# A change to a kernel

A Trainium2 kernel in raw Bass. Each change is traced through the code before it is run; then its result is given, and at the end why.

## The inputs

From the reference program:

~~~python
kernel_name = 'mk_gnn_resnorm_d4_gnn_r64_59b76c'
~~~

The reference program's inputs, by name, type and shape:

~~~text
x: float32 [10000, 512]
src: int32 [5000]
dst: int32 [5000]
L0_gnn_W1: float32 [512, 512]
L0_gnn_b1: float32 [512]
L0_gnn_W2: float32 [512, 512]
L0_gnn_b2: float32 [512]
L1_gnn_W_l: float32 [512, 512]
L1_gnn_b_l: float32 [512]
L1_gnn_W_r: float32 [512, 512]
L1_gnn_gamma: float32 [512]
L1_gnn_beta: float32 [512]
L2_gnn_W1: float32 [512, 1024]
L2_gnn_a_src1: float32 [4, 256]
L2_gnn_a_dst1: float32 [4, 256]
L2_gnn_b1: float32 [1024]
L2_gnn_W2: float32 [1024, 1024]
L2_gnn_a_src2: float32 [4, 256]
L2_gnn_a_dst2: float32 [4, 256]
L2_gnn_b2: float32 [1024]
L2_gnn_Wfc: float32 [1024, 512]
L2_gnn_bfc: float32 [512]
L3_gnn_W: float32 [512, 512]
L3_gnn_b: float32 [512]
L3_gnn_gamma: float32 [512]
L3_gnn_beta: float32 [512]
~~~

## The kernel

This version passes the check below. Parts that the changes do not touch are left out, as marked.

~~~python
from contextlib import ExitStack
import concourse.bass as bass
from concourse import mybir
F32 = mybir.dt.float32
F16 = mybir.dt.float16
I32 = mybir.dt.int32
ALU = mybir.AluOpType
ACT = mybir.ActivationFunctionType
AX = mybir.AxisListType
ds = bass.ds
P = 128
D = 512
HC = 1024
HEADS = 4
C = HC // HEADS
S = 4
# ... lines 17 to 22 left out
W_SCALE = 256.0
# ... lines 24 to 27 left out
CARRY_IN = (0, 96)
CARRY_OUT = (96, 0)
W_GIN1, W_GIN2, W_SAGE_L, W_SAGE_R, W_GAT1, W_GAT2, W_FC, W_GCN = 0, 1, 2, 3, 4, 6, 10, 12
UNITS = 13
# ... lines 32 to 37 stand in the diff
        self.edges = edges
        self.groups = -(-nodes // (2 * GROUP)) * 2
        self.padded = self.groups * GROUP
        self.sent = self.padded - 1
        self.edge_cols = -(-(edges + 1) // P)
        self.edge_rows = self.edge_cols * P
        self.tiles = -(-edges // (4 * EDGES)) * 4
# ... lines 45 to 48 left out
class Signal:
    def __init__(self, sem, base):
        self.sem, self.base = sem, base
    def at(self, n):
        return self.base + n
class Signals:
    def __init__(self, nc, ctx):
        self.nc, self.ctx, self.sems, self.total, self.raised = nc, ctx, {}, {}, []
    def take(self, name, total, software=False):
        if name not in self.sems:
            self.sems[name] = self.ctx.enter_context(self.nc.semaphore(name))
            self.total[name] = 0 if software else 1
            if not software:
                self.raised.append(self.sems[name])
        s = Signal(self.sems[name], self.total[name])
        self.total[name] += total
        return s
    def raise_all(self, eng, which):
        for sem in self.raised[which::5]:
            eng.sem_inc(sem, 1)
    def pair(self, name, total, software=False):
        return [self.take(f"{name}{u}", total, software) for u in range(2)]
    def four(self, name, total, software=False):
        return [self.take(f"{name}{v}", total, software) for v in range(4)]
class Steps:
    def __init__(self, sig):
        self.sig, self.first, self.n = sig, 0, 0
    def begin(self, first):
        self.first, self.n = first, 0
    def mark(self, ins):
        ins.then_inc(self.sig.sem, 1)
        self.n += 1
        return self.sig.at(self.first + self.n)
def settle(eng, kn):
    eng.sem_inc(kn.passed, 1)
# ... lines 84 to 90 left out
def following(i, u):
    return i + u, 1 - u
def in_quads(eng, n, body):
    if n > 4:
        with eng.Fori(0, n // 4 - 1) as i:
            for v in range(4):
                body(i, v, 4)
    for v in range(4):
        body(n // 4 - 1, v, 3 - v)
def after(i, v, by):
    return i + (v + by) // 4, (v + by) % 4
def in_two(i, v):
    return i * 2 + v // 2, v % 2
class Kernel:
    def __init__(self, nc, ctx, dims, dram):
        self.nc, self.ctx, self.d, self.dram = nc, ctx, dims, dram
        self.sig = Signals(nc, ctx)
        self.stages = []
# ... lines 109 to 112 left out
        def sb(name, shape, dt):
            return ctx.enter_context(nc.sbuf_tensor(name, shape, dt))
        self.ident = sb("ident", [P, P], F32)
        self.ones = sb("ones", [P, P], F32)
        self.w_hi = sb("w_hi", [P, UNITS, 4 * D], F16)
        self.w_lo = sb("w_lo", [P, UNITS, 4 * D], F16)
        self.wa_hi = sb("wa_hi", [P, 12, 2 * HEADS], F16)
# ... lines 120 to 124 left out
        self.same = sb("same", [P, d.tiles * P], F16)
        self.dst_f = sb("dst_f", [P, d.tiles], F32)
        self.src_i = sb("src_i", [P, d.tiles], I32)
        self.dst_i = sb("dst_i", [P, d.tiles], I32)
# ... lines 129 to 134 stand in the diff
        self.bn_shift = sb("bn_shift", [P, 4], F32)
        self.bn_stats = sb("bn_stats", [P, 4, 2 * 6 * (d.groups // 2)], F32)
        self.minus_half = sb("minus_half", [P, d.tiles], F32)
        self.eps = sb("eps", [P, S], F32)
        self.bank = [ctx.enter_context(nc.psum_tensor(f"bank{n}", [P, D], F32)) for n in range(8)]
    def weights(self, lo, unit, k, n, width):
        w = self.w_lo if lo else self.w_hi
        per = 4 * D // width
        at = (k % per) * width + n * D
        return w[:, unit + k // per, at:at + D]
    def buffer(self, mem, name, shape, dt):
        self.buffers += 1
        return mem.enter_context(self.nc.sbuf_tensor(f"{name}_{self.buffers}", shape, dt))
    def add(self, stage):
        self.stages.append(stage)
    def run(self):
        nc = self.nc
        meet = self.meet
# ... lines 153 to 160 stand in the diff
                if which in stage:
                    stage[which](eng)
                eng.drain().then_inc(meet, 1)
                eng.wait_ge(meet, 5 * (n + 2))
# ... lines 165 to 179 left out
def split_product(pe, out, stationary, moving, chunks):
    for k in range(chunks):
        s_hi, s_lo = stationary(k)
        m_hi, m_lo = moving(k)
        last = k == chunks - 1
        pe.matmul(out, s_lo, m_hi, start=(k == 0), stop=False)
# ... lines 186 to 260 stand in the diff
        g = nc.gpsimd
        g.memset(blank[:, 0:HC], 0.0)
        a = st.mark(g.memset(kn.ones[:], 1.0))
        st.mark(g.memset(kn.ident[:], 0.0))
        g.memset(kn.eps[:], EPS)
# ... lines 266 to 286 stand in the diff
            pool.indirect_dma_start(dram["sorted"], bass.IndirectOffsetOnAxis(ap=place[:, j:j + 1], axis=0),
                                    pairs[:, j, :], None)\
                .then_inc((sorted_first[j] if j < 2 else sorted_out).sem, 16)
        pool.wait_ge(sorted_out.sem, sorted_out.at(16 * (J - 1)))
# ... lines 291 to 358 stand in the diff
    mem = ExitStack()
    def sb(name, shape, dt):
        return kn.buffer(mem, name, shape, dt)
# ... lines 362 to 364 left out
    spread = [sb(f"spread{u}", [P, P], F32) for u in range(2)]
    same_f = [sb(f"same_f{u}", [P, P], F32) for u in range(2)]
    one = [sb(f"one{u}", [P, 1], F32) for u in range(2)]
# ... lines 368 to 373 stand in the diff
    row_done = kn.sig.pair("row_done", T // 2)
    same_done = kn.sig.pair("same_done", T // 2)
    same_f_done = kn.sig.pair("same_f_done", T // 2)
# ... lines 377 to 383 stand in the diff
    def sync(sp):
        sp.dma_start(rec[1:96], rows(1, 95, EDGES, T)).then_inc(rec_in.sem, 16)
        sp.dma_start(rec[97:128], rows(96, 31, EDGES, T)).then_inc(rec_in.sem, 16)
        for u in range(2):
            for p, first in ((CARRY_IN[u], u * EDGES), (CARRY_OUT[u], (u + 1) * EDGES)):
                sp.dma_start(rec[p:p + 1, u:T:2, :], rows(first, 1, 2 * EDGES, T // 2)).then_inc(rec_in.sem, 16)
    def vector(dve):
        v = nc.vector
        dve.wait_ge(rec_in.sem, rec_in.at(16 * 6))
        v.tensor_copy(kn.dst_f[:], rec[:, :, 1]).then_inc(cols.sem, 1)
# ... lines 394 to 397 left out
        v.tensor_tensor(equal_next[:], kn.dst_f[:], next_f[:], ALU.is_equal).then_inc(cols.sem, 1)
        dve.wait_ge(cols.sem, cols.at(5))
        v.scalar_tensor_tensor(out=kn.final_i[:], in0=equal_next[:], scalar=float(FAR), in1=kn.dst_f[:],
                               op0=ALU.mult, op1=ALU.add).then_inc(cols.sem, 1)
        dve.wait_ge(cols.sem, cols.at(6))
        for u in range(2):
            v.memset(kn.final_i[CARRY_IN[u]:CARRY_IN[u] + 1, u:T:2], FAR).then_inc(cols.sem, 1)
        for u in range(2):
# ... lines 406 to 443 stand in the diff
    AHEAD = 3
    mem = ExitStack()
    def several(n, name, shape, dt):
        return [kn.buffer(mem, f"{name}{u}", shape, dt) for u in range(n)]
    rows = several(4, "e_rows", [P, D], F32)
    gather_at = several(4, "e_gather_at", [P, 1], I32)
    lhs = several(2, "e_lhs", [P, P], F32)
    out = several(2, "e_out", [P, D], F32)
    final_at = several(2, "e_final_at", [P, 1], I32)
    total = [kn.bank[u] for u in range(2)]
# ... lines 454 to 456 left out
    lhs_ready = pair("lhs_ready", H)
    carried = pair("carried", H)
    summed = pair("summed", H)
    evacuated = pair("evacuated", H)
    start = take("start", 1)
    def gpsimd(pool):
        g = nc.gpsimd
        def gather(i, v, n):
            j, u = in_two(i, v)
            if not (isinstance(i, int) and i == 0):
                pool.wait_ge(summed[u].sem, summed[u].at(j - 1))
            g.tensor_copy(gather_at[v][:], kn.src_i[:, ds(i * 4 + v, 1)]).then_inc(indexed.sem, 1)
# ... lines 469 to 474 left out
        def tile(i, v, left):
            t = i * 4 + v
            j, u = in_two(i, v)
            n = t + 1 + AHEAD + t if left >= AHEAD else T + t
            if left >= AHEAD:
                gather(*after(i, v, AHEAD), n)
            pool.wait_ge(scattered[u].sem, scattered[u].at(j * 16))
            g.tensor_copy(final_at[u][:], kn.final_i[:, ds(t, 1)]).then_inc(indexed.sem, 1)
            pool.wait_ge(indexed.sem, indexed.at(n + 1))
            pool.wait_ge(evacuated[u].sem, evacuated[u].at(j + 1))
            settle(pool, kn)
            pool.indirect_dma_start(dram["sum"], bass.IndirectOffsetOnAxis(ap=final_at[u][:], axis=0),
                                    out[u][:], None, bounds_check=d.nodes - 1, oob_is_err=False)\
                .then_inc(scattered[u].sem, 16)
        for v in range(AHEAD):
            gather(0, v, v + 1)
        in_quads(pool, T, tile)
# ... lines 492 to 523 stand in the diff
            j, u = in_two(i, v)
            pe.wait_ge(lhs_ready[u].sem, lhs_ready[u].at(j + 1))
            pe.wait_ge(carried[u].sem, carried[u].at(j + 1))
            pe.wait_ge(evacuated[u].sem, evacuated[u].at(j))
            pe.matmul(total[u][:], lhs[u][:], rows[v][:], start=True, stop=True).then_inc(summed[u].sem, 1)
        in_quads(pe, T, tile)
    mem.close()
    return {"gpsimd": gpsimd, "vector": vector, "scalar": scalar, "tensor": tensor}
def degree_stage(kn):
    nc, d, dram, take = kn.nc, kn.d, kn.dram, kn.sig.take
    T = d.tiles
# ... lines 535 to 541 stand in the diff
                .then_inc(dinv_out.sem, 16)
        pool.wait_ge(dinv_out.sem, dinv_out.at(16 * T))
        for t in range(T):
            pool.indirect_dma_start(kn.src_dinv[:, t:t + 1], None, dram["dinv"],
                                    bass.IndirectOffsetOnAxis(ap=kn.src_i[:, t:t + 1], axis=0),
                                    bounds_check=d.padded - 1, oob_is_err=False).then_inc(dinv_in.sem, 16)
        pool.wait_ge(dinv_in.sem, dinv_in.at(16 * T))
        for u in range(2):
            nc.gpsimd.memset(kn.src_dinv[CARRY_IN[u]:CARRY_IN[u] + 1, u:T:2], 1.0).then_inc(fixed.sem, 1)
        pool.wait_ge(fixed.sem, fixed.at(2))
    return {"gpsimd": gpsimd}
def edge_attention_stage(kn, rows_dram, logits_dram):
    nc, d, dram, take, pair, four = kn.nc, kn.d, kn.dram, kn.sig.take, kn.sig.pair, kn.sig.four
    T, H, Q = d.tiles, d.tiles // 2, d.tiles // 4
    AHEAD = 3
    mem = ExitStack()
# ... lines 558 to 561 left out
    K = HEADS
# ... lines 563 to 568 left out
    spread = two("a_spread", [P, K, P], F32)
# ... lines 570 to 574 left out
    lhs = two("a_lhs", [P, K, P], F32)
# ... lines 576 to 580 left out
    total = [[kn.bank[2 * u], kn.bank[2 * u + 1]] for u in range(2)]
    row_ps = [kn.bank[4 + u][:].rearrange("p (h q) -> p h q", h=K) for u in range(2)]
# ... lines 583 to 592 left out
    row_done = pair("row_done", H)
    shift_ready = pair("shift_ready", H)
    weighed = pair("weighed", H)
    lhs_ready = pair("lhs_ready", H)
    den_done = pair("den_done", H)
    summed = pair("summed", H)
# ... lines 599 to 602 left out
    def gpsimd(pool):
        g = nc.gpsimd
        def gather(i, v, n):
            t = i * 4 + v
            j, u = in_two(i, v)
            if not (isinstance(i, int) and i == 0):
                pool.wait_ge(summed[u].sem, summed[u].at(j - 1))
            g.tensor_copy(gather_at[v][:], kn.src_i[:, ds(t, 1)]).then_inc(indexed.sem, 1)
            g.tensor_copy(dst_at[v][:], kn.dst_i[:, ds(t, 1)]).then_inc(indexed.sem, 1)
# ... lines 612 to 620 left out
        def tile(i, v, left):
            t = i * 4 + v
            j, u = in_two(i, v)
            n = (t + 1 + AHEAD) * 2 + t if left >= AHEAD else 2 * T + t
            if left >= AHEAD:
                gather(*after(i, v, AHEAD), n)
            pool.wait_ge(scattered[u].sem, scattered[u].at(j * 16))
            g.tensor_copy(final_at[u][:], kn.final_i[:, ds(t, 1)]).then_inc(indexed.sem, 1)
            pool.wait_ge(indexed.sem, indexed.at(n + 1))
            pool.wait_ge(evacuated[u].sem, evacuated[u].at(j + 1))
            settle(pool, kn)
            pool.indirect_dma_start(dram["sum_gat"], bass.IndirectOffsetOnAxis(ap=final_at[u][:], axis=0),
                                    out[u][:], None, bounds_check=d.nodes - 1, oob_is_err=False)\
                .then_inc(scattered[u].sem, 16)
# ... lines 635 to 639 left out
    def vector(dve):
        v = nc.vector
        v.memset(total[1][0][0:1, :], 0.0).then_inc(start.sem, 1)
# ... lines 643 to 714 left out
    def scalar(act):
# ... lines 716 to 721 left out
        def tile(i, v, left):
# ... lines 723 to 733 left out
            for h in range(K):
                ins = act.activation(out[u][:, h * C:(h + 1) * C],
                                     total[u][h // 2][:, (h % 2) * C:(h % 2 + 1) * C], ACT.Copy,
                                     scale=rden[u][:, h:h + 1])
# ... lines 738 to 768 left out
        self.kn, self.nc, n = kn, kn.nc, kn.d.groups
# ... lines 770 to 793 left out
def gin_stage(kn):
    nc, d, dram, take, pair = kn.nc, kn.d, kn.dram, kn.sig.take, kn.sig.pair
    G, H = d.groups, d.groups // 2
    mem = ExitStack()
# ... lines 798 to 815 left out
    hi_done = take("hi_done", 4 * G)
    lo_done = take("lo_done", 4 * G)
# ... lines 818 to 821 left out
    prod = take("prod", S * G)
# ... lines 823 to 825 left out
    def sync(sp):
        def load(i, u):
            sp.wait_ge(rows_out[u].sem, rows_out[u].at(i * S))
            sp.dma_start(x[u][:], node_rows(dram["x"], i, u)).then_inc(x_in[u].sem, 16)
            sp.wait_ge(stored[u].sem, stored[u].at(i * 16))
            sp.dma_start(z[u][:], node_rows(dram["sum"], i, u)).then_inc(sum_in[u].sem, 16)
        def group(i, u, last):
            if not last:
                load(*following(i, u))
            sp.wait_ge(rows_out[u].sem, rows_out[u].at(i * S + S))
            sp.dma_start(node_rows(dram["x1"], i, u), z[u][:]).then_inc(stored[u].sem, 16)
        load(0, 0)
        in_pairs(sp, G, group)
        for u in range(2):
            sp.wait_ge(stored[u].sem, stored[u].at(16 * H))
    def gpsimd(pool):
        def group(i, u, last):
            pool.wait_ge(z_ready[u].sem, z_ready[u].at(i * S + S))
            nc.gpsimd.tensor_tensor(x[u][:], x[u][:], kn.gin_b2[:].unsqueeze(1).broadcast_to([P, S, D]), ALU.add)\
                .then_inc(x_ready[u].sem, 1)
            norm.pool(pool, i * 2 + u)
        in_pairs(pool, G, group)
# ... lines 848 to 880 left out
    def scalar(act):
# ... lines 882 to 886 left out
        def group(i, u, last):
            g = i * 2 + u
            for m in range(4):
# ... lines 890 to 893 left out
                act.activation(r_f[m % 2][:], mm[m][:], ACT.Relu, scale=GIN_UNSCALE * GIN_SCALE,
                               bias=kn.vec_scaled[:, V_GIN_B1 + m:V_GIN_B1 + m + 1]).then_inc(r_done.sem, 1)
# ... lines 896 to 934 left out
def linear_stage(kn, layer):
    nc, d, dram, take, pair = kn.nc, kn.d, kn.dram, kn.sig.take, kn.sig.pair
    G, H = d.groups, d.groups // 2
    sage = layer == "sage"
    chunks = 8 if sage else 4
    unit = W_SAGE_L if sage else W_GCN
    bias = V_SAGE_B if sage else V_GCN_B
    x_dram = dram["x1"] if sage else dram["x3"]
    mem = ExitStack()
# ... lines 944 to 958 left out
    hi_done = take("hi_done", chunks * G)
    lo_done = take("lo_done", chunks * G)
# ... lines 961 to 968 left out
            sp.dma_start(z[u][:], node_rows(dram["sum"], i, u)).then_inc(sum_in[u].sem, 16)
# ... lines 970 to 1072 left out
    nc, take = kn.nc, kn.sig.take
    mem = ExitStack()
# ... lines 1075 to 1078 left out
    def vector(dve):
        v = nc.vector
        for m in range(4):
            v.bn_aggr(mv[:, m, :], kn.bn_stats[:, m, :]).then_inc(steps.sem, 1)
        dve.wait_ge(steps.sem, steps.at(6))
        v.tensor_tensor(kn.bn_scale[:], rstd[:], kn.vec[:, gamma:gamma + 4], ALU.mult).then_inc(steps.sem, 1)
        dve.wait_ge(steps.sem, steps.at(7))
        v.tensor_tensor(neg[:], mv[:, :, 0], kn.bn_scale[:], ALU.mult).then_inc(steps.sem, 1)
        dve.wait_ge(steps.sem, steps.at(8))
        v.tensor_tensor(kn.bn_shift[:], kn.vec[:, beta:beta + 4], neg[:], ALU.subtract).then_inc(steps.sem, 1)
    def gpsimd(pool):
        g = nc.gpsimd
        pool.wait_ge(steps.sem, steps.at(4))
        g.tensor_scalar(rstd[:], mv[:, :, 1], EPS, None, ALU.add).then_inc(steps.sem, 1)
        pool.wait_ge(steps.sem, steps.at(5))
        g.tensor_tensor(rstd[:], rstd[:], kn.minus_half[:, 0:1].broadcast_to([P, 4]), ALU.pow).then_inc(steps.sem, 1)
    mem.close()
    return {"vector": vector, "gpsimd": gpsimd}
def batch_norm_stage(kn, layer):
    nc, d, dram, take, pair = kn.nc, kn.d, kn.dram, kn.sig.take, kn.sig.pair
    G, H = d.groups, d.groups // 2
    sage = layer == "sage"
    func = ACT.Relu if sage else ACT.Gelu
    x_dram, out_dram = (dram["x1"], dram["x2"]) if sage else (dram["x3"], dram["out"])
    K = HEADS
    mem = ExitStack()
# ... lines 1105 to 1113 left out
        wide = two("b_wide", [P, HC], F32)
# ... lines 1115 to 1128 left out
    hi_done = take("hi_done", 4 * G if sage else 0)
    lo_done = take("lo_done", 4 * G if sage else 0)
    prod = take("prod", 2 * S * G if sage else 0)
# ... lines 1132 to 1166 left out
    def gpsimd(pool):
        in_pairs(pool, G, lambda i, u, last: norm.pool(pool, i * 2 + u))
# ... lines 1169 to 1214 left out
    def scalar(act):
        def apply(i, u):
            act.wait_ge(h_in[u].sem, h_in[u].at(i * 16 + 16))
            for m in range(4):
                act.activation(h[u][:, m, :], h[u][:, m, :], func, scale=kn.bn_scale[:, m:m + 1],
                               bias=kn.bn_shift[:, m:m + 1]).then_inc(f_done[u].sem, 1)
# ... lines 1221 to 1297 left out
def gat_stage(kn, layer):
    nc, d, dram, take, pair = kn.nc, kn.d, kn.dram, kn.sig.take, kn.sig.pair
    G, H = d.groups, d.groups // 2
    first = layer == 1
    K = HEADS
    CH = HC // P
    bias = V_GAT1_B if first else V_GAT2_B
# ... lines 1305 to 1307 left out
    mem = ExitStack()
# ... lines 1309 to 1315 left out
    if first:
        wide = two("t_wide", [P, HC], F32)
# ... lines 1318 to 1331 left out
    prod = take("prod", products * G)
# ... lines 1333 to 1344 left out
    def ahead(i):
        return not (isinstance(i, int) and i == H - 1)
# ... lines 1347 to 1406 left out
    def vector(dve):
        v = nc.vector
        def combine(i, u):
            dve.wait_ge(sum_in[u].sem, sum_in[u].at(i * 16 + 16))
            for s in range(S):
                w = h_in[s % 2]
                dve.wait_ge(w.sem, w.at(i * 64 + u * 32 + (s // 2) * 16 + 16))
                for h in range(K):
                    cols = slice(h * C, (h + 1) * C)
                    ins = v.scalar_tensor_tensor(out=z[u][:, s, cols], in0=hrow[s % 2][:, cols],
# ... lines 1417 to 1419 left out
        def group(i, u, last):
# ... lines 1421 to 1423 left out
            if first:
                dve.wait_ge(al_stored[u].sem, al_stored[u].at(i * 16))
                for s in range(S):
                    dve.wait_ge(al_prod.sem, al_prod.at(g * S + s + 1))
                    v.tensor_scalar(al[u][:, s, :], al_ps, UNSCALE, None, ALU.mult).then_inc(al_done.sem, 1)
                return
            dve.wait_ge(x_ready.sem, x_ready.at(g + 1))
            for s in range(S):
                dve.wait_ge(prod.sem, prod.at(g * S + s + 1))
                v.scalar_tensor_tensor(out=x[:, s, :], in0=mm[s][:], scalar=UNSCALE, in1=x[:, s, :],
                                       op0=ALU.mult, op1=ALU.add).then_inc(y_done.sem, 1)
# ... lines 1435 to 1440 left out
    def scalar(act):
        def parts(i, u, chunks):
            g = i * 2 + u
            for k in chunks:
                act.wait_ge(turned[u].sem, turned[u].at(i * CH + k + 1))
                act.wait_ge(r_lo_done.sem, r_lo_done.at(g * CH + (k - 1 if k >= 2 else 0)))
                act.activation(r_f[k % 2][:], tp[k % 2][:], ACT.Relu, scale=A_SCALE,
                               bias=kn.vec_scaled[:, bias + k:bias + k + 1]).then_inc(r_done.sem, 1)
                act.wait_ge(r_done.sem, r_done.at(g * CH + k + 1))
                act.copy(r_hi[:, u, k, :], r_f[k % 2][:]).then_inc(r_hi_done.sem, 1)
        def group(i, u, last):
            g = i * 2 + u
            for n in range(products):
                if first:
                    s, half = divmod(n, 2)
                    w = wide_stored[s % 2]
                    act.wait_ge(w.sem, w.at(g * 32 + (s // 2) * 16))
                    act.wait_ge(prod.sem, prod.at(g * products + n + 1))
# ... lines 1459 to 1464 left out
    def tensor(pe):
# ... lines 1466 to 1473 left out
        def group(i, u, last):
            g = i * 2 + u
            pe.wait_ge(r_lo_done.sem, r_lo_done.at(g * CH + CH))
            for n in range(products):
                s, half = divmod(n, 2) if first else (n, 0)
                split = lambda k: (r_hi[:, u, k, s * P:(s + 1) * P], r_lo[:, u, k, s * P:(s + 1) * P])
                unit, width = (W_GAT2, HC) if first else (W_FC, D)
# ... lines 1481 to 1484 left out
                split_product(pe, mm[half if first else s][:], split,
                              lambda k: (kn.weights(False, unit, k, half, width),
                                         kn.weights(True, unit, k, half, width)), CH).then_inc(prod.sem, 1)
# ... lines 1488 to 1498 left out
def graph_layers_kernel(nc, nodes, edges, io):
    d = Dims(nodes, edges)
    dram = dict(io)
    def scratch(name, shape, dt=F32):
        dram[name] = nc.dram_tensor(name, shape, dt, kind="Internal").ap()
# ... lines 1504 to 1509 left out
    for name in ("h1", "h2"):
        scratch(name, (d.padded, HC))
    for name in ("al1", "al2"):
        scratch(name, (d.padded, 2 * HEADS))
    scratch("h", (4, P, d.padded))
    with ExitStack() as ctx:
# ... lines 1516 to 1526 stand in the diff
        kn.add(gat_stage(kn, 1))
        kn.add(edge_attention_stage(kn, dram["h2"], dram["al2"]))
        kn.add(gat_stage(kn, 2))
        kn.add(edge_sum_stage(kn, dram["x3"], kn.src_dinv, ones))
# ... lines 1531 to 1534 left out
def lay_out(inputs, d):
# ... lines 1536 to 1542 left out
    def unit(w):
        k, n = w.shape
        per = 4 * D // n
        return w.reshape(k // P // per, per, P, n).transpose(0, 2, 1, 3).reshape(-1, P, 4 * D)
    weights = [np.asarray(inputs["L0_gnn_W1"]), np.asarray(inputs["L0_gnn_W2"]),
# ... lines 1548 to 1553 left out
    attention = np.stack([np.stack([np.asarray(inputs[f"L2_gnn_a_src{n}"]).reshape(-1),
# ... lines 1555 to 1581 left out
~~~

## The check

Each version is built for the chip and then run in the instruction-level simulator with its race detector on. The run must end, and the outputs must be finite and agree with the reference within bounds. A version can fail by a data race, a semaphore race, a deadlock, NaN or inf, wrong values, a read of memory that it has not written, or a refusal by the build. The simulator fills memory that was never written with NaN and refuses most reads of bytes that still belong to an earlier tile. The race detector takes semaphore waits and drains, with what follows from them, as order. Queue order serves between TensorE's matmuls and transposes, except in the row-tile case below; on another engine it does not order a compute instruction's write after an earlier compute instruction's read, whatever the distance. It also counts as data races, when nothing orders them, two engines on one PSUM bank and 32-partition quadrant, reads included; two matmuls from different row tiles of one tiling mode into one bank and quadrant; and two Pool instructions in which different Q7 cores both read or both write the same 16 partitions, the cores being counted from each operand's start partition. A wait on an engine's compute instruction covers its earlier compute instructions. Most reads of SBUF or PSUM bytes last written under another tensor's name are refused, padding included.

## Change 1, to the kernel above

~~~diff
--- before.py
+++ after.py
@@ -32,6 +32,7 @@
 V_GIN_B1, V_SAGE_B, V_SAGE_G, V_SAGE_BETA, V_GAT1_B, V_GAT2_B, V_GCN_B, V_GCN_G, V_GCN_BETA = (
     0, 4, 8, 12, 16, 24, 32, 36, 40)
 VECTORS = 44
+ENGINES = ("sync", "gpsimd", "scalar", "vector", "tensor")
 class Dims:
     def __init__(self, nodes, edges):
         self.nodes = nodes
@@ -129,6 +130,7 @@
         self.final_i = sb("final_i", [P, d.tiles], I32)
         self.count = sb("count", [P, d.tiles], F32)
         self.mean_scale = sb("mean_scale", [P, d.tiles], F32)
+        self.degree = sb("degree", [P, d.tiles], F32)
         self.dinv = sb("dinv_sb", [P, d.tiles], F32)
         self.src_dinv = sb("src_dinv", [P, d.tiles], F32)
         self.bn_scale = sb("bn_scale", [P, 4], F32)
@@ -153,8 +155,7 @@
         block = self.ctx.enter_context(nc.Block())
         stages = self.stages
         def program(eng, which):
-            names = ("sync", "gpsimd", "scalar", "vector", "tensor")
-            self.sig.raise_all(eng, names.index(which))
+            self.sig.raise_all(eng, ENGINES.index(which))
             eng.drain().then_inc(meet, 1)
             eng.wait_ge(meet, 5)
             for n, stage in enumerate(stages):
@@ -186,75 +187,68 @@
         pe.matmul(out, s_hi, m_lo, start=False, stop=False)
         mm = pe.matmul(out, s_hi, m_hi, start=False, stop=last)
     return mm
+def together(*stages):
+    def programs(which):
+        def run(eng):
+            for stage in stages:
+                if which in stage:
+                    stage[which](eng)
+        return run
+    return {which: programs(which) for which in ENGINES}
 def setup_stage(kn):
     nc, d, dram, take = kn.nc, kn.d, kn.dram, kn.sig.take
     J = d.edge_cols
+    JV = -(-J * 3 // 7)
     mem = ExitStack()
     def sb(name, shape, dt):
         return kn.buffer(mem, name, shape, dt)
     blank = sb("blank", [P, HC + HEADS], F32)
     dst_row = sb("dst_row", [P, J * P], I32)
     key_row = sb("key_row", [P, J * P], F32)
-    junk = dst_row[:, 0:J * P // 2].bitcast(F16)
+    junk = [dst_row[:, u * (J * P // 2):(u + 1) * (J * P // 2)].bitcast(F16) for u in range(2)]
     pairs = sb("pairs", [P, J, 2], I32)
     key_col = sb("key_col", [P, J], F32)
+    key_half = sb("key_half", [P, J], F32)
     j_col = sb("j_col", [P, J], F32)
     before = sb("before", [P, P], F32)
     junk2 = sb("junk2", [P, P], F16)
     less = sb("less", [P, J], F32)
     tied = sb("tied", [P, J], F32)
+    signs = sb("signs", [P, J], F32)
     place = sb("place", [P, J], I32)
-    stage_w = [sb(f"stage_w{u}", [P, 4 * D], F32) for u in range(2)]
-    a_rows = sb("a_rows", [P, 2, HC], F32)
-    prod = sb("prod", [P, HC], F32)
-    wa = sb("wa", [P, 12, 2 * HEADS], F32)
     sentinel = sb("sentinel", [1, 2], I32)
     small_in = take("small_in", 16 * 3)
     dst_in = take("dst_in", 16)
     pairs_in = take("pairs_in", 16)
-    a_in = [take(f"a_in{n}", 16) for n in range(2)]
-    zeroed = take("zeroed", 16 * (2 * d.groups + 1))
     blank_ready = take("blank_ready", 1)
+    zeroed = take("zeroed", 16 * (d.groups + 1))
+    kn.wide_zeroed = take("wide_zeroed", 16 * d.groups)
     pool_steps = Steps(take("pool_steps", 10))
-    w_in = [take("w_in0", 16 * 7), take("w_in1", 16 * 6)]
-    w_hi_done = take("w_hi_done", UNITS)
-    w_done = take("w_done", UNITS)
-    wa_read = take("wa_read", 6 * 2 * 2 + 1)
-    wa_steps = take("wa_steps", 12 * 4 + 2)
-    order = take("order", 2 * J + 6)
+    order = take("order", JV + J + 7)
+    sign_steps = take("sign_steps", J - JV)
     vec_done = take("vec_done", 2)
     sorted_out = take("sorted_out", 16 * (J - 1), software=True)
     sorted_first = kn.sig.pair("scattered", 16, software=True)
-    gat_units = list(range(W_GAT1, W_FC))
     def sync(sp):
         sp.dma_start(dst_row[:], dram["dst"].partition_broadcast(P)).then_inc(dst_in.sem, 16)
         sp.dma_start(pairs[:], dram["edges"]).then_inc(pairs_in.sem, 16)
         sp.dma_start(kn.vec[:], dram["vectors"]).then_inc(small_in.sem, 16)
         sp.dma_start(kn.gin_b2[:], dram["gin_b2"].partition_broadcast(P)).then_inc(small_in.sem, 16)
         sp.dma_start(kn.fc_b[:], dram["fc_b"].partition_broadcast(P)).then_inc(small_in.sem, 16)
-        for n in range(2):
-            if n == 1:
-                sp.wait_ge(wa_read.sem, wa_read.at(4 * 2))
-            sp.dma_start(a_rows[:], dram["attention"][n].partition_broadcast(P)).then_inc(a_in[n].sem, 16)
-            for unit in (range(0, 6) if n == 0 else range(6, UNITS)):
-                if unit >= 2:
-                    sp.wait_ge(w_done.sem, w_done.at(unit - 1))
-                    done = sum(2 * 2 for g in gat_units if g <= unit - 2)
-                    if done:
-                        sp.wait_ge(wa_read.sem, wa_read.at(done))
-                sp.dma_start(stage_w[unit % 2][:], dram["weights"][unit]).then_inc(w_in[unit % 2].sem, 16)
         sp.wait_ge(blank_ready.sem, blank_ready.at(1))
         rows = d.padded // P
         per = rows // d.groups
         wide = dram["sum_gat"].rearrange("(p r) c -> p r c", r=rows)
         thin = dram["sum"].rearrange("(p r) c -> p r c", r=rows)
         for g in range(d.groups):
-            sp.dma_start(wide[:, g * per:(g + 1) * per, :],
-                         blank[:].unsqueeze(1).broadcast_to([P, per, HC + HEADS])).then_inc(zeroed.sem, 16)
             sp.dma_start(thin[:, g * per:(g + 1) * per, :],
                          blank[:, 0:D].unsqueeze(1).broadcast_to([P, per, D])).then_inc(zeroed.sem, 16)
         sp.dma_start(dram["dinv"].rearrange("(p r) c -> p (r c)", p=P), kn.ones[:, 0:rows]).then_inc(zeroed.sem, 16)
-        sp.wait_ge(zeroed.sem, zeroed.at(16 * (2 * d.groups + 1)))
+        for g in range(d.groups):
+            sp.dma_start(wide[:, g * per:(g + 1) * per, :],
+                         blank[:].unsqueeze(1).broadcast_to([P, per, HC + HEADS])).then_inc(kn.wide_zeroed.sem, 16)
+        sp.wait_ge(zeroed.sem, zeroed.at(16 * (d.groups + 1)))
+        sp.wait_ge(kn.wide_zeroed.sem, kn.wide_zeroed.at(16 * d.groups))
     def gpsimd(pool):
         st = pool_steps
         st.begin(0)
@@ -266,21 +260,21 @@
         b = st.mark(g.memset(kn.minus_half[:], -0.5))
         pool.wait_ge(st.sig.sem, a)
         g.memset(blank[:, HC:], 1.0).then_inc(blank_ready.sem, 1)
-        pool.wait_ge(st.sig.sem, b)
-        st.mark(g.affine_select(out=kn.ident[:], in_=kn.ident[:], compare_op=ALU.not_equal, fill=1.0,
-                                base=0, pattern=[[-1, P]], channel_multiplier=1))
-        st.mark(g.affine_select(out=before[:], in_=kn.ones[:], compare_op=ALU.is_gt, fill=0.0,
-                                base=0, pattern=[[-1, P]], channel_multiplier=1))
         st.mark(g.iota(key_row[:].rearrange("p (j q) -> p j q", q=P), [[1, J], [0, P]], base=0,
                        channel_multiplier=0, allow_small_or_imprecise_dtypes=True))
         st.mark(g.iota(j_col[:], [[1, J]], base=0, channel_multiplier=0,
                        allow_small_or_imprecise_dtypes=True))
+        st.mark(g.affine_select(out=before[:], in_=kn.ones[:], compare_op=ALU.is_gt, fill=0.0,
+                                base=0, pattern=[[-1, P]], channel_multiplier=1))
+        pool.wait_ge(st.sig.sem, b)
+        st.mark(g.affine_select(out=kn.ident[:], in_=kn.ident[:], compare_op=ALU.not_equal, fill=1.0,
+                                base=0, pattern=[[-1, P]], channel_multiplier=1))
         st.mark(g.memset(sentinel[:, 0:1], 0))
         st.mark(g.memset(sentinel[:, 1:2], d.sent))
         n = st.mark(g.memset(kn.src_dinv[:], 1.0))
         pool.wait_ge(st.sig.sem, n)
         pool.dma_start(dram["sorted"][0:1, :], sentinel[:]).then_inc(sorted_out.sem, 16)
-        pool.wait_ge(order.sem, order.at(2 * J + 6))
+        pool.wait_ge(order.sem, order.at(JV + J + 7))
         pool.wait_ge(small_in.sem, small_in.at(48))
         pool.wait_ge(pairs_in.sem, pairs_in.at(16))
         for j in range(J):
@@ -291,68 +285,125 @@
         for first in sorted_first:
             pool.wait_ge(first.sem, first.at(16))
     def scalar(act):
-        for unit in range(UNITS):
-            act.wait_ge(w_in[unit % 2].sem, w_in[unit % 2].at(16 * (unit // 2 + 1)))
-            act.activation(kn.w_hi[:, unit, :], stage_w[unit % 2][:], ACT.Copy, scale=W_SCALE)\
-               .then_inc(w_hi_done.sem, 1)
+        act.wait_ge(order.sem, order.at(3))
+        with act.Fori(0, J - JV) as j:
+            act.wait_ge(sign_steps.sem, sign_steps.at(j))
+            act.activation(junk[1], key_row[:], ACT.Sign, scale=-1.0, bias=key_half[:, ds(j + JV, 1)],
+                           accum_out=signs[:, ds(j + JV, 1)]).then_inc(sign_steps.sem, 1)
         act.wait_ge(small_in.sem, small_in.at(48))
         act.mul(kn.vec_scaled[:, 0:V_GIN_B1 + 4], kn.vec[:, 0:V_GIN_B1 + 4], GIN_SCALE).then_inc(vec_done.sem, 1)
         act.mul(kn.vec_scaled[:, V_GIN_B1 + 4:], kn.vec[:, V_GIN_B1 + 4:], A_SCALE).then_inc(vec_done.sem, 1)
     def vector(dve):
         v = nc.vector
-        dve.wait_ge(pool_steps.sig.sem, pool_steps.sig.at(10))
+        dve.wait_ge(pool_steps.sig.sem, pool_steps.sig.at(6))
         dve.wait_ge(dst_in.sem, dst_in.at(16))
         dve.wait_ge(pairs_in.sem, pairs_in.at(16))
-        dve.wait_ge(small_in.sem, small_in.at(48))
         v.scalar_tensor_tensor(out=key_row[:], in0=dst_row[:], scalar=float(J), in1=key_row[:],
                                op0=ALU.mult, op1=ALU.add).then_inc(order.sem, 1)
         v.scalar_tensor_tensor(out=key_col[:], in0=pairs[:, :, 1], scalar=float(J), in1=j_col[:],
                                op0=ALU.mult, op1=ALU.add).then_inc(order.sem, 1)
-        with dve.Fori(0, J) as j:
-            dve.wait_ge(order.sem, order.at(j * 2 + 2))
-            v.tensor_scalar(junk, key_row[:], key_col[:, ds(j, 1)], None, ALU.is_lt, ALU.add,
-                            accum_out=less[:, ds(j, 1)]).then_inc(order.sem, 1)
+        dve.wait_ge(order.sem, order.at(2))
+        v.tensor_scalar(key_half[:], key_col[:], -0.5, None, ALU.add).then_inc(order.sem, 1)
+        def ties(j):
             v.scalar_tensor_tensor(out=junk2[:], in0=key_row[:, ds(j * P, P)], scalar=key_col[:, ds(j, 1)],
                                    in1=before[:], op0=ALU.is_equal, op1=ALU.mult,
                                    accum_out=tied[:, ds(j, 1)]).then_inc(order.sem, 1)
-        dve.wait_ge(order.sem, order.at(2 * J + 2))
+        with dve.Fori(0, JV) as j:
+            dve.wait_ge(order.sem, order.at(j * 2 + 3))
+            v.tensor_scalar(junk[0], key_row[:], key_col[:, ds(j, 1)], None, ALU.is_lt, ALU.add,
+                            accum_out=less[:, ds(j, 1)]).then_inc(order.sem, 1)
+            ties(j)
+        with dve.Fori(0, J - JV) as j:
+            dve.wait_ge(order.sem, order.at(j + 2 * JV + 3))
+            ties(j + JV)
+        dve.wait_ge(sign_steps.sem, sign_steps.at(J - JV))
+        dve.wait_ge(order.sem, order.at(JV + J + 3))
+        v.tensor_scalar(less[:, JV:], signs[:, JV:], float(J * P), 0.5, ALU.add, ALU.mult).then_inc(order.sem, 1)
+        dve.wait_ge(order.sem, order.at(JV + J + 4))
         v.tensor_tensor(less[:], less[:], tied[:], ALU.add).then_inc(order.sem, 1)
-        dve.wait_ge(order.sem, order.at(2 * J + 3))
-        v.tensor_scalar(less[:], less[:], 1.0, None, ALU.add).then_inc(order.sem, 1)
-        dve.wait_ge(order.sem, order.at(2 * J + 4))
-        v.tensor_copy(place[:], less[:]).then_inc(order.sem, 2)
-        n = 0
-        for unit in range(UNITS):
-            dve.wait_ge(w_in[unit % 2].sem, w_in[unit % 2].at(16 * (unit // 2 + 1)))
-            dve.wait_ge(w_hi_done.sem, w_hi_done.at(unit + 1))
-            v.scalar_tensor_tensor(out=kn.w_lo[:, unit, :], in0=stage_w[unit % 2][:], scalar=W_SCALE,
+        dve.wait_ge(order.sem, order.at(JV + J + 5))
+        v.tensor_scalar(place[:], less[:], 1.0, None, ALU.add).then_inc(order.sem, 2)
+        v.memset(kn.bn_stats[:], 0.0)
+    mem.close()
+    return {"sync": sync, "gpsimd": gpsimd, "scalar": scalar, "vector": vector}
+def plain_weights(kn, mem):
+    nc, dram, take = kn.nc, kn.dram, kn.sig.take
+    units = [n for n in range(UNITS) if not W_GAT1 <= n < W_FC]
+    stage_w = [kn.buffer(mem, f"p_stage{u}", [P, 4 * D], F32) for u in range(2)]
+    w_in = [take("w_in0", 16 * 4), take("w_in1", 16 * 3)]
+    scaled = take("w_scaled", len(units))
+    hi_done = take("w_hi_done", len(units))
+    lo_done = take("w_lo_done", len(units))
+    def sync(sp):
+        for n, unit in enumerate(units):
+            if n >= 2:
+                sp.wait_ge(lo_done.sem, lo_done.at(n - 1))
+            sp.dma_start(stage_w[n % 2][:], dram["weights"][unit]).then_inc(w_in[n % 2].sem, 16)
+    def scalar(act):
+        for n, unit in enumerate(units):
+            w = stage_w[n % 2]
+            act.wait_ge(w_in[n % 2].sem, w_in[n % 2].at(16 * (n // 2 + 1)))
+            act.mul(w[:], w[:], W_SCALE).then_inc(scaled.sem, 1)
+            act.wait_ge(scaled.sem, scaled.at(n + 1))
+            act.copy(kn.w_hi[:, unit, :], w[:]).then_inc(hi_done.sem, 1)
+    def gpsimd(pool):
+        for n, unit in enumerate(units):
+            pool.wait_ge(hi_done.sem, hi_done.at(n + 1))
+            nc.gpsimd.tensor_tensor(kn.w_lo[:, unit, :], stage_w[n % 2][:], kn.w_hi[:, unit, :], ALU.subtract)\
+                .then_inc(lo_done.sem, 1)
+    return {"sync": sync, "scalar": scalar, "gpsimd": gpsimd}
+def attention_weights(kn, mem):
+    nc, dram, take = kn.nc, kn.dram, kn.sig.take
+    units = list(range(W_GAT1, W_FC))
+    stage_w = [kn.buffer(mem, f"f_stage{u}", [P, 4 * D], F32) for u in range(2)]
+    a_rows = kn.buffer(mem, "a_rows", [P, 2, HC], F32)
+    prod = kn.buffer(mem, "f_prod", [P, HC], F32)
+    wa = kn.buffer(mem, "f_wa", [P, 12, 2 * HEADS], F32)
+    a_in = [take(f"a_in{n}", 16) for n in range(2)]
+    w_in = [take(f"w_in{n}", 16 * 3) for n in range(2)]
+    w_hi_done = take("w_hi_done", len(units))
+    w_done = take("w_lo_done", len(units))
+    wa_read = take("wa_read", 4 * len(units))
+    wa_done = take("wa_done", 4 * len(units) + 2)
+    def sync(sp):
+        sp.dma_start(a_rows[:], dram["attention"][0].partition_broadcast(P)).then_inc(a_in[0].sem, 16)
+        for n, unit in enumerate(units):
+            if n >= 2:
+                sp.wait_ge(w_done.sem, w_done.at(n - 1))
+                sp.wait_ge(wa_read.sem, wa_read.at(4 * (n - 1)))
+            if unit == W_GAT2:
+                sp.wait_ge(wa_read.sem, wa_read.at(4 * n))
+                sp.dma_start(a_rows[:], dram["attention"][1].partition_broadcast(P)).then_inc(a_in[1].sem, 16)
+            sp.dma_start(stage_w[n % 2][:], dram["weights"][unit]).then_inc(w_in[n % 2].sem, 16)
+    def vector(dve):
+        v = nc.vector
+        done = 0
+        for n, unit in enumerate(units):
+            layer = 0 if unit < W_GAT2 else 1
+            dve.wait_ge(w_in[n % 2].sem, w_in[n % 2].at(16 * (n // 2 + 1)))
+            v.tensor_scalar(kn.w_hi[:, unit, :], stage_w[n % 2][:], W_SCALE, None, ALU.mult)\
+                .then_inc(w_hi_done.sem, 1)
+            dve.wait_ge(w_hi_done.sem, w_hi_done.at(n + 1))
+            v.scalar_tensor_tensor(out=kn.w_lo[:, unit, :], in0=stage_w[n % 2][:], scalar=W_SCALE,
                                    in1=kn.w_hi[:, unit, :], op0=ALU.mult, op1=ALU.subtract)\
                 .then_inc(w_done.sem, 1)
-            if unit not in gat_units:
-                continue
-            layer = 0 if unit < W_GAT2 else 1
             dve.wait_ge(a_in[layer].sem, a_in[layer].at(16))
             for half in range(2):
-                k = 2 * (unit - W_GAT1) + half
-                w = stage_w[unit % 2][:, half * HC:(half + 1) * HC]
+                w = stage_w[n % 2][:, half * HC:(half + 1) * HC]
                 for side in range(2):
-                    if n:
-                        dve.wait_ge(wa_steps.sem, wa_steps.at(n))
+                    dve.wait_ge(wa_done.sem, wa_done.at(done))
                     v.tensor_tensor(prod[:], w, a_rows[:, side, :], ALU.mult).then_inc(wa_read.sem, 1)
-                    n_read = 4 * (unit - W_GAT1) + 2 * half + side + 1
-                    dve.wait_ge(wa_read.sem, wa_read.at(n_read))
-                    v.tensor_reduce(wa[:, k, side * HEADS:(side + 1) * HEADS],
+                    done += 1
+                    dve.wait_ge(wa_read.sem, wa_read.at(done))
+                    v.tensor_reduce(wa[:, 2 * n + half, side * HEADS:(side + 1) * HEADS],
                                     prod[:].rearrange("p (h c) -> p h c", h=HEADS), AX.X, ALU.add)\
-                        .then_inc(wa_steps.sem, 2)
-                    n += 2
-        dve.wait_ge(wa_steps.sem, wa_steps.at(n))
-        v.tensor_scalar(kn.wa_hi[:], wa[:], W_SCALE, None, ALU.mult).then_inc(wa_steps.sem, 1)
-        dve.wait_ge(wa_steps.sem, wa_steps.at(n + 1))
+                        .then_inc(wa_done.sem, 1)
+        dve.wait_ge(wa_done.sem, wa_done.at(done))
+        v.tensor_scalar(kn.wa_hi[:], wa[:], W_SCALE, None, ALU.mult).then_inc(wa_done.sem, 1)
+        dve.wait_ge(wa_done.sem, wa_done.at(done + 1))
         v.scalar_tensor_tensor(out=kn.wa_lo[:], in0=wa[:], scalar=W_SCALE, in1=kn.wa_hi[:],
-                               op0=ALU.mult, op1=ALU.subtract).then_inc(wa_steps.sem, 1)
-        v.memset(kn.bn_stats[:], 0.0).then_inc(wa_read.sem, 1)
-    mem.close()
-    return {"sync": sync, "gpsimd": gpsimd, "scalar": scalar, "vector": vector}
+                               op0=ALU.mult, op1=ALU.subtract).then_inc(wa_done.sem, 1)
+    return {"sync": sync, "vector": vector}
 def tiles_stage(kn):
     nc, d, dram, take = kn.nc, kn.d, kn.dram, kn.sig.take
     T = d.tiles
@@ -368,6 +419,8 @@
     tmp = sb("tmp", [P, T], F32)
     row_ps = [kn.bank[u][:, 0:P] for u in range(2)]
     count_ps = [kn.bank[2 + u][:, 0:1] for u in range(2)]
+    def ahead(i):
+        return not (isinstance(i, int) and i == T // 2 - 1)
     rec_in = take("rec_in", 16 * 6)
     cols = take("cols", 9)
     spread_done = kn.sig.pair("spread_done", T // 2)
@@ -377,7 +430,7 @@
     count_done = kn.sig.pair("count_done", T // 2)
     carried = kn.sig.pair("carried", T // 2)
     counts = take("counts", T)
-    ends = take("ends", 6)
+    ends = take("ends", 3)
     def rows(first, partitions, step, n):
         base = dram["sorted"]
         return bass.AP(base.tensor, base.offset + 2 * first, [[2, partitions], [2 * step, n], [1, 4]])
@@ -406,38 +459,51 @@
             ins = v.memset(one[u][:], 1.0)
         ins.then_inc(cols.sem, 1)
         dve.wait_ge(cols.sem, cols.at(9))
-        def tile(i, u, last):
+        def spread_out(i, u):
+            v.tensor_scalar(spread[u][:], kn.ones[:], kn.dst_f[:, ds(i * 2 + u, 1)], None, ALU.mult)\
+                .then_inc(spread_done[u].sem, 1)
+        def compare(i, u):
             t = i * 2 + u
-            c = CARRY_OUT[u]
-            v.tensor_scalar(spread[u][:], kn.ones[:], kn.dst_f[:, ds(t, 1)], None, ALU.mult)\
-                .then_inc(spread_done[u].sem, 1)
             dve.wait_ge(row_done[u].sem, row_done[u].at(i + 1))
             v.tensor_scalar(same_f[u][:], row_ps[u], kn.dst_f[:, ds(t, 1)], None, ALU.is_equal)\
                 .then_inc(same_f_done[u].sem, 1)
             v.tensor_scalar(kn.same[:, ds(t * P, P)], row_ps[u], kn.dst_f[:, ds(t, 1)], None, ALU.is_equal)\
                 .then_inc(same_done[u].sem, 1)
+        def tile(i, u, last):
+            c = CARRY_OUT[u]
+            if not last:
+                compare(*following(i, u))
+            if ahead(i):
+                spread_out(i + 1, u)
             dve.wait_ge(count_done[u].sem, count_done[u].at(i + 1))
-            v.tensor_copy(kn.count[:, ds(t, 1)], count_ps[u]).then_inc(counts.sem, 1)
             v.tensor_copy(one[1 - u][c:c + 1, :], count_ps[u][c:c + 1, :]).then_inc(carried[u].sem, 1)
+            v.tensor_copy(kn.count[:, ds(i * 2 + u, 1)], count_ps[u]).then_inc(counts.sem, 1)
+        spread_out(0, 0)
+        spread_out(0, 1)
+        compare(0, 0)
         in_pairs(dve, T, tile)
         dve.wait_ge(counts.sem, counts.at(T))
         v.tensor_scalar(tmp[:], kn.count[:], 1.0, None, ALU.max).then_inc(ends.sem, 1)
-        v.tensor_scalar(kn.dinv[:], kn.count[:], 1.0, None, ALU.add).then_inc(ends.sem, 1)
+        v.tensor_scalar(kn.degree[:], kn.count[:], 1.0, None, ALU.add).then_inc(ends.sem, 1)
         dve.wait_ge(ends.sem, ends.at(1))
         v.reciprocal(kn.mean_scale[:], tmp[:]).then_inc(ends.sem, 1)
-    def gpsimd(pool):
-        pool.wait_ge(ends.sem, ends.at(3))
-        nc.gpsimd.tensor_tensor(kn.dinv[:], kn.dinv[:], kn.minus_half[:], ALU.pow).then_inc(ends.sem, 3)
     def tensor(pe):
+        def row(i, u):
+            pe.wait_ge(spread_done[u].sem, spread_done[u].at(i + 1))
+            pe.wait_ge(same_done[u].sem, same_done[u].at(i))
+            pe.matmul(row_ps[u], spread[u][:], kn.ident[:], start=True, stop=True).then_inc(row_done[u].sem, 1)
         def tile(i, u, last):
-            pe.wait_ge(spread_done[u].sem, spread_done[u].at(i + 1))
-            pe.matmul(row_ps[u], spread[u][:], kn.ident[:], start=True, stop=True).then_inc(row_done[u].sem, 1)
             pe.wait_ge(same_f_done[u].sem, same_f_done[u].at(i + 1))
             pe.wait_ge(carried[1 - u].sem, carried[1 - u].at(i + u))
+            pe.wait_ge(counts.sem, counts.at(i * 2))
             pe.matmul(count_ps[u], same_f[u][:], one[u][:], start=True, stop=True).then_inc(count_done[u].sem, 1)
+            if ahead(i):
+                row(i + 1, u)
+        row(0, 0)
+        row(0, 1)
         in_pairs(pe, T, tile)
     mem.close()
-    return {"sync": sync, "vector": vector, "tensor": tensor, "gpsimd": gpsimd}
+    return {"sync": sync, "vector": vector, "tensor": tensor}
 def edge_sum_stage(kn, rows_dram, in_scale, out_scale):
     nc, d, dram, take, pair, four = kn.nc, kn.d, kn.dram, kn.sig.take, kn.sig.pair, kn.sig.four
     T, H, Q = d.tiles, d.tiles // 2, d.tiles // 4
@@ -492,32 +558,28 @@
         for u in range(2):
             pool.wait_ge(scattered[u].sem, scattered[u].at(16 * H))
     def vector(dve):
-        v_ = nc.vector
-        v_.memset(total[1][0:1, :], 0.0).then_inc(start.sem, 1)
-        def tile(i, v, left):
+        nc.vector.memset(total[1][0:1, :], 0.0).then_inc(start.sem, 1)
+    def scalar(act):
+        act.wait_ge(start.sem, start.at(1))
+        def matrix_and_carry(i, v):
             t = i * 4 + v
             j, u = in_two(i, v)
-            dve.wait_ge(summed[u].sem, summed[u].at(j))
-            v_.tensor_scalar(lhs[u][:], kn.same[:, ds(t * P, P)], in_scale[:, ds(t, 1)], None, ALU.mult)\
-              .then_inc(lhs_ready[u].sem, 1)
-        in_quads(dve, T, tile)
-    def scalar(act):
-        act.wait_ge(start.sem, start.at(1))
-        def carry(i, v):
-            j, u = in_two(i, v)
             c = CARRY_IN[u]
+            act.wait_ge(summed[u].sem, summed[u].at(j))
+            act.activation(lhs[u][:], kn.same[:, ds(t * P, P)], ACT.Copy, scale=in_scale[:, ds(t, 1)])\
+               .then_inc(lhs_ready[u].sem, 1)
             act.wait_ge(gathered[v].sem, gathered[v].at(i * 16 + 16))
             act.wait_ge(summed[1 - u].sem, summed[1 - u].at(j + u))
             act.copy(rows[v][c:c + 1, :], total[1 - u][c:c + 1, :]).then_inc(carried[u].sem, 1)
         def tile(i, v, left):
             j, u = in_two(i, v)
             if left:
-                carry(*after(i, v, 1))
+                matrix_and_carry(*after(i, v, 1))
             act.wait_ge(summed[u].sem, summed[u].at(j + 1))
             act.wait_ge(scattered[u].sem, scattered[u].at(j * 16))
             act.activation(out[u][:], total[u][:], ACT.Copy, scale=out_scale[:, ds(i * 4 + v, 1)])\
                .then_inc(evacuated[u].sem, 1)
-        carry(0, 0)
+        matrix_and_carry(0, 0)
         in_quads(act, T, tile)
     def tensor(pe):
         def tile(i, v, left):
@@ -535,7 +597,10 @@
     dinv_out = take("dinv_out", 16 * T, software=True)
     dinv_in = take("dinv_in", 16 * T, software=True)
     fixed = take("fixed", 2)
+    dinv_done = take("dinv_done", 1)
     def gpsimd(pool):
+        nc.gpsimd.tensor_tensor(kn.dinv[:], kn.degree[:], kn.minus_half[:], ALU.pow).then_inc(dinv_done.sem, 1)
+        pool.wait_ge(dinv_done.sem, dinv_done.at(1))
         for t in range(T):
             pool.indirect_dma_start(dram["dinv"], bass.IndirectOffsetOnAxis(ap=kn.final_i[:, t:t + 1], axis=0),
                                     kn.dinv[:, t:t + 1], None, bounds_check=d.nodes - 1, oob_is_err=False)\
@@ -1516,11 +1581,15 @@
         kn = Kernel(nc, ctx, d, dram)
         ones = kn.ones
         kn.add(setup_stage(kn))
-        kn.add(tiles_stage(kn))
-        kn.add(edge_sum_stage(kn, dram["x"], ones, ones))
+        with ExitStack() as mem:
+            weights = plain_weights(kn, mem)
+            kn.add(together(tiles_stage(kn), weights))
+        with ExitStack() as mem:
+            weights = attention_weights(kn, mem)
+            kn.add(together(edge_sum_stage(kn, dram["x"], ones, ones), weights))
         kn.add(gin_stage(kn))
         kn.add(edge_sum_stage(kn, dram["x1"], ones, kn.mean_scale))
-        kn.add({**linear_stage(kn, "sage"), **degree_stage(kn)})
+        kn.add(together(linear_stage(kn, "sage"), degree_stage(kn)))
         kn.add(norm_coefficients_stage(kn, V_SAGE_G, V_SAGE_BETA))
         kn.add(batch_norm_stage(kn, "sage"))
         kn.add(edge_attention_stage(kn, dram["h1"], dram["al1"]))
~~~

### Trace

1. Hunks in order.
- `ENGINES` constant; `kn.degree` `[P, tiles]` F32; `raise_all` index taken from `ENGINES`.
- `together` runs several stages' programs one after another per engine.
- Setup: the weights move out; `junk` becomes two halves of `dst_row`; new `key_half`, `signs`, `sign_steps`, `wide_zeroed`; `order` is recounted; the pool step order changes; ScalarE counts columns JV..J-1 by Sign.
- `plain_weights` (sync, scalar, gpsimd) and `attention_weights` (sync, vector), with `w_in`, `w_scaled`, `w_hi_done`, `w_lo_done`, `wa_read`, `wa_done`.
- Tiles: software pipelining over banks 0-3, `spread`, `same_f`, `one`; `counts` gets a new wait; `ends` is 3; the pool part is removed.
- Edge sum: `lhs` is built on ScalarE. Degree: `pow` moves here, with `dinv_done`. The main list uses `together`.

2. Pool steps in setup: `a`=1, ident memset 2, `b`=3, key_row iota 4, j_col 5, `before` 6, ident select 7, sentinel 8 and 9, src_dinv 10. The total of 10 matches. VectorE waits for 6 and reads `key_row`, `j_col`, `before`, all written by then. `before` reads `kn.ones` after the wait on `a`. The ident select follows the wait on `b`, which covers the ident memset. `blank_ready` covers `blank[:, 0:HC]`, `blank[:, HC:]` and `ones` for the sync DMAs. `small_in` is no longer awaited by VectorE, whose setup program reads none of those tensors; ScalarE waits 48 before reading `kn.vec`.

3. `order`: two keys give 2, `key_half` 3. First loop, trip j waits `j*2+3`: trip 0 waits 3, trip 1 waits 5 after two increments, and the end is 2JV+3. Second loop trip 0 waits 2JV+3, then rises by one per trip to JV+J+3. The signs rescale gives +4, the add +5, and `place` adds 2, so +7. Pool waits JV+J+7. Each wait equals the increments already issued, and `junk[0]` and `junk2` rewrites are ordered.

4. Can ScalarE's `junk[1]` collide? `dst_row` is read only by the first VectorE instruction, and ScalarE waits for 3. Halves 0 and 1 are J*P//2 int32 each, so J*P fp16 elements each, and disjoint. Within the ScalarE loop the wait `sign_steps.at(j)` orders each rewrite. Both engines only read `key_row` then. `key_half` is complete at 3. No overlap remains.

5. Is the sign count the same number? Sign(-key_row + key_col - 0.5) is +1 for key_row < key_col and -1 otherwise; the integer keys leave no zero. The sum is 2L - J*P; adding J*P and halving gives L. The Trainium skill's ScalarE page gives one fused fp32 affine, and Sign has a 1-ULP budget there. Half-integers are exact for keys below 2^23. `signs[:, JV:]` is exactly what ScalarE wrote, and VectorE waits `J - JV`. The unwritten part `signs[:, :JV]` is never read. `place` as int32 receives an integer plus one. An accumulator output and a `[P,1]` bias are both operands ScalarE takes.

6. Zeroing: `zeroed` gets groups + 1 DMAs, `wide_zeroed` gets groups; both are awaited before the drain. The unmarked `bn_stats` memset is closed by the stage's drain and `meet`.

7. `plain_weights`: units 0,1,2,3,10,11,12, seven in all; `w_in0` gets n=0,2,4,6 (four) and `w_in1` three, matching. n=0: DMA, mul in place after 16, copy after `scaled` 1, Pool subtract after `hi_done` 1. n=2: DMA waits `lo_done.at(1)`, the subtract of n=0, which follows mul and copy of n=0. n=6 waits 5, the subtract of n=4. Each semaphore has one DMA in flight. Value: 256w minus fp16(256w), as before. Pool operands are all SBUF and start at partition 0.

8. `attention_weights`: units 4..9, n=0..5. n=2 waits `w_done` 1 and `wa_read` 4, then, being `W_GAT2`, `wa_read` 8, so both layer-0 units have finished reading `a_rows`; it reloads. VectorE reaches 8 using only n=0 and n=1, already issued, so there is no cycle. n=5 waits 4 and 16, covering n=3. `prod` is rewritten after `wa_done.at(done)`, starting at 0, and reduced after `wa_read`. `wa_done` ends at 26 = 4*6+2. All 12 by 8 columns of `wa` are written, k = 2n+half as before.

9. Do the joined stages share a semaphore or bytes? Weight names against tiles' `rec_in, cols, *_done, carried, counts, ends`: none equal. Edge sum uses `summed`, `carried`, `lhs_ready`, `evacuated`, `start` and similar: none equal among the printed names. The weight buffers stay open in the outer `with` while the stage allocates, so the addresses are disjoint. Weight space beside edge sum is 16 + 8 + 4 KiB + 384 B, which the old setup also carried beside larger rows.

10. Tiles, by hand. VectorE: spread 0, spread 1, compare 0; tile 0: compare 1, spread 2, wait count 0, carry, count. PE: row 0, row 1, count 0, row 2, count 1, row 3.
- Does spread 2 overwrite `spread[0]` under row 0? compare 0 had already waited `row_done[0].at(1)`. In general compare t precedes spread t+2.
- Row 2 writes bank 0 after `same_done[0].at(1)`, which covers both comparison reads.
- compare t+1 writes `same_f[1-u]`, last read by count t-1, whose `count_done` was awaited in tile t-1.
- Carry t writes `one[1-u]`, read by count t-1: the same wait covers it.

11. Moving the `kn.count` copy after the carry: can PE overwrite bank 2+u early? Count 2 waits `counts.at(2)`, tiles 0 and 1; count 3 also waits 2, including tile 1. For a middle i, counts 2i and 2i+1 wait 2i, so tiles through 2i-1 are copied. While the copy of t runs, count t+1 goes to the other bank. Does that wait deadlock? Count 2 needs VectorE's tile 1, which needs compare 2, hence row 2, already issued after count 0. In the last pair `ahead` is false; rows and spreads total T/2 per parity, and `compare` is skipped only at `last`. It closes.

12. `ends`: tmp, degree, reciprocal make 3, and the reciprocal waits 1. `kn.degree` is written whole before degree_stage reads it on Pool; `dinv_done` precedes the indirect DMAs from `kn.dinv`. A stage dict merge used to let degree's gpsimd replace any of linear's. Linear's own programs stand partly in omitted lines; `together` would run both rather than lose one.

13. Edge sum on ScalarE: mc(0), then mc(1), evac 0, mc(2), evac 1. mc(t+1) writes `lhs[1-u]` after `summed` shows matmul t-1. Its carry waits matmul t, which needs lhs t, carry t and evac t-2, all earlier on ScalarE. Final tile: left 0, no mc, evacuation only. No cycle is formed. Reads of `total[u]` (carry, evacuation) precede `evacuated[u]`, awaited by matmul t+2. The VectorE memset of bank 1 is ordered through `start`, carry 0, and `carried` before matmul 0. fp16 input, fp32 output and pointer scale are legal on ScalarE.

14. The riskiest access is the delayed `kn.count` read of banks 2 and 3, closed by `pe.wait_ge(counts.sem, counts.at(i * 2))`. No fault was found on the printed lines. What remains is the total semaphore count, which cannot be formed, and the builder's handling of a dynamic accumulator column on ScalarE. The forecast is a pass.

Verdict before the run: it passes the check (chance of passing: 87 in 100).

### Result

The version passed the check.

## Why change 1 passed

A near version failed with a data race:

~~~text
RaceCondition: Single-core race (core 0)
WRITE(rec_17) without proper synchronization with prior op WRITE(p_stage0_15) that updates w_in0 to 65, but this WRITE only waited on w_in0 >= 49. Both are SDMA packets (numbered per (queue, engine) ring, over the whole run, in the order their producers registered them): prior is packets on HWDGE queue of SP (qSPDynamicHW) engines 0,1,2,3,4,5,6,7,8,9,10,11,12,13,14,15 (#52 on engine 0); current is packets on HWDGE queue of SP (qSPDynamicHW) engines 0,1,2,3,4 (#53 on engine 0): the two DMAs spray these bytes over their engines differently (or the simulator does not know which engine moves which [cut]
[cut]
~~~

From that version to this one (the hunks that bear on the fault; 5 others are left out):

~~~diff
--- before.py
+++ after.py
@@ -326,8 +327,7 @@
     mem.close()
     return {"sync": sync, "gpsimd": gpsimd, "scalar": scalar, "vector": vector}
-def plain_weights(kn):
+def plain_weights(kn, mem):
     nc, dram, take = kn.nc, kn.dram, kn.sig.take
     units = [n for n in range(UNITS) if not W_GAT1 <= n < W_FC]
-    mem = ExitStack()
     stage_w = [kn.buffer(mem, f"p_stage{u}", [P, 4 * D], F32) for u in range(2)]
     w_in = [take("w_in0", 16 * 4), take("w_in1", 16 * 3)]
@@ -352,10 +352,8 @@
             nc.gpsimd.tensor_tensor(kn.w_lo[:, unit, :], stage_w[n % 2][:], kn.w_hi[:, unit, :], ALU.subtract)\
                 .then_inc(lo_done.sem, 1)
-    mem.close()
     return {"sync": sync, "scalar": scalar, "gpsimd": gpsimd}
-def attention_weights(kn):
+def attention_weights(kn, mem):
     nc, dram, take = kn.nc, kn.dram, kn.sig.take
     units = list(range(W_GAT1, W_FC))
-    mem = ExitStack()
     stage_w = [kn.buffer(mem, f"f_stage{u}", [P, 4 * D], F32) for u in range(2)]
     a_rows = kn.buffer(mem, "a_rows", [P, 2, HC], F32)
@@ -406,5 +404,4 @@
         v.scalar_tensor_tensor(out=kn.wa_lo[:], in0=wa[:], scalar=W_SCALE, in1=kn.wa_hi[:],
                                op0=ALU.mult, op1=ALU.subtract).then_inc(wa_done.sem, 1)
-    mem.close()
     return {"sync": sync, "vector": vector}
 def tiles_stage(kn):
@@ -1585,6 +1582,10 @@
         ones = kn.ones
         kn.add(setup_stage(kn))
-        kn.add(together(plain_weights(kn), tiles_stage(kn)))
-        kn.add(together(edge_sum_stage(kn, dram["x"], ones, ones), attention_weights(kn)))
+        with ExitStack() as mem:
+            weights = plain_weights(kn, mem)
+            kn.add(together(tiles_stage(kn), weights))
+        with ExitStack() as mem:
+            weights = attention_weights(kn, mem)
+            kn.add(together(edge_sum_stage(kn, dram["x"], ones, ones), weights))
         kn.add(gin_stage(kn))
         kn.add(edge_sum_stage(kn, dram["x1"], ones, kn.mean_scale))
~~~

The easiest place to break is the memory of the weight buffers, because their programs now run in one stage with `tiles_stage` or `edge_sum_stage`. `with ExitStack() as mem:` around `plain_weights(kn, mem)` and `tiles_stage(kn)` keeps `p_stage0` and `p_stage1` allocated while `rec` and the other tile buffers get theirs, so the addresses are disjoint. The attention weights are held the same way.

The near version closed its own `mem` inside `plain_weights`, before `tiles_stage` allocated. `rec_17` could then take the bytes of `p_stage0_15`, although both programs ran in one stage with no drain between them.

The message's numbers follow. `w_in0` starts at 1, and its four DMAs raise it to 17, 33, 49 and 65. At n=6 SP waits `lo_done.at(5)`, the subtract of n=4, which implies `w_in0` >= 49. SP then issues the last `p_stage0` DMA. Weights came first in `together`, so the `rec` DMAs followed with no wait for 65. These two DMA writes on SP's queue are not ordered by that queue: the message reports it, and the Trainium skill's DMA page says only the completion semaphore orders them.

Tiles now run first, but the disjoint addresses alone remove this overlap. The move of `pow` to `degree_stage` has no part in this message.

The trace in hindsight. Step 9 decided it: "The weight buffers stay open in the outer `with` while the stage allocates, so the addresses are disjoint." That is the line whose absence failed in the near version. Step 14 ranked the delayed `kn.count` read as riskiest; the recounted `counts.at(i * 2)` wait does close it, but the near run points to the buffer lifetime. Step 12 rested partly on omitted lines of `linear_stage`, and step 9 compared only printed semaphore names and took the old setup's rows as larger without the value of `J`. The pass settles step 14's doubts about the semaphore total and the dynamic accumulator column for this build and the simulator; a run on the chip is not run.

To carry over. When two program sets are merged into one stage without a drain between them, check that the scope holding each set's buffers stays open until the other set has allocated. Issuing two DMAs on one queue does not order one's write after the other's write of the same bytes.
